# A change to a kernel

A Trainium2 kernel in raw Bass. Each change is traced through the code before it is run; then its result is given, and at the end why.

## The inputs

From the reference program:

~~~python
kernel_name = 'mk_adj_preln_d4_adj_128_38d3dd'
~~~

The reference program's inputs, by name, type and shape:

~~~text
x: float32 [64, 256, 128]
adj: float32 [256, 256]
L0_gnn_b_lin: float32 [256]
L0_gnn_a: float32 [256]
L1_gnn_Wi: float32 [128, 128]
L1_gnn_bi: float32 [128]
L1_gnn_We: float32 [256, 1]
L1_gnn_be: float32 [1]
L1_gnn_Wn: float32 [256, 128]
L1_gnn_bn: float32 [128]
L1_gnn_Wm: float32 [256, 128]
L1_gnn_bm: float32 [128]
L2_gnn_q: float32 [128, 128]
L2_gnn_k: float32 [128, 128]
L2_gnn_v: float32 [128, 128]
L3_gnn_w3_w: float32 [128, 256]
L3_gnn_w3_b: float32 [128]
L3_gnn_u3_w: float32 [128, 128]
L3_gnn_u3_b: float32 [128]
L3_gnn_w4_w: float32 [128, 256]
L3_gnn_w4_b: float32 [128]
L3_gnn_w5_w: float32 [128, 256]
L3_gnn_w5_b: float32 [128]
L3_gnn_u5_w: float32 [128, 128]
L3_gnn_u5_b: float32 [128]
~~~

## The kernel

This version passes the check below. Parts that the changes do not touch are left out, as marked.

~~~python
from contextlib import ExitStack
import concourse.bass as bass
from concourse import mybir
F32 = mybir.dt.float32
ALU = mybir.AluOpType
ACT = mybir.ActivationFunctionType
AXIS = mybir.AxisListType
P = 128
N = 256
NB = N // P
E = 256
EC = E // P
NEG_SLOPE0 = 0.2
MASK_ALPHA1 = 0.005
LN_EPS = 1e-5
STEPS = 5
LOGIT_BOUND2 = 8.0
GROUPS = 4
ROWS = P // GROUPS
LOTS_B = EC * ROWS
LOTS = 2 * LOTS_B
BLOCKS = GROUPS * NB
RING = 8
ROUNDS = LOTS // RING
LEAD = 4
POST = dict(score=5, exp=6, transpose=10, copy=11, aggregate=12, tanh=14, residual=15)
PRE = dict(stats=40, norm=43, transpose=46, copy=48, project=56, evacuate=61)
LN1 = dict(stats=17, norm=20, transpose=22, copy=24)
L1 = dict(project=26, exp=28, elu=29, edge_terms=31, edge_copy=33, tanh=34, mask=36, aggregate=39, agg_copy=42,
          receive=44, recv_exp=46, recv_elu=47, out=50, residual=53)
LN2 = dict(stats=56, norm=59, transpose=68, copy=70)
L2 = dict(project=73, copy=77, scores=80, tanh=84, exp=86, mask=89, aggregate=94, residual=100)
LN3 = dict(stats=2, norm=5, transpose=8, copy=10)
L3_AT, L3_PERIOD = 12, 22
L3 = dict(message=0, copy=2, gates=4, reset=7, update=8, candidate=10, z_gate=12, tanh=13, state=15, transpose=18, back=20)
SRC_COLS = slice(2 * N - 4, 2 * N)
LOADS_COUNT = 24
DVE_CONST_TURNED, DVE_CONST_ALL = 10, 13
VECTOR_BLOCK, SCALAR_BLOCK = 2.63, 3.57
def stage_costs():
    vector, scalar = [0.0] * LOTS, [0.0] * LOTS
    def put(costs, table, at, **stages):
        for name, cost in stages.items():
            costs[at + table[name]] += cost
    for half in (0, LOTS_B):
        put(vector, POST, half, score=7, transpose=1.5, residual=3.4)
        put(scalar, POST, half, exp=10, copy=4.8, tanh=5)
        put(vector, PRE, half, stats=5.5, evacuate=8.5)
        put(scalar, PRE, half, norm=5, copy=2.6, evacuate=4.8)
    for ln in (LN1, LN2, LN3):
        put(vector, ln, 0, stats=11, norm=10 if ln is not LN3 else 0)
        put(scalar, ln, 0, norm=10 if ln is LN3 else 0, copy=4.8)
    put(vector, L1, 0, elu=10, edge_copy=1.3, mask=12, agg_copy=6, recv_elu=10, residual=6)
    put(scalar, L1, 0, exp=5.7, edge_copy=4.8, tanh=14.2, agg_copy=4.8, recv_exp=5.7)
    put(vector, L2, 0, copy=6, mask=11.4, residual=11.8)
    put(scalar, L2, 0, copy=4.8, tanh=9.6, exp=9.5)
    for s in range(STEPS):
        put(vector, L3, L3_AT + s * L3_PERIOD, update=6, state=18)
        put(scalar, L3, L3_AT + s * L3_PERIOD, copy=4.8, reset=5.7, z_gate=5.7, tanh=5.7, back=4.8 if s < STEPS - 1 else 0)
    return vector, scalar
def share_blocks():
    vector, scalar = stage_costs()
    shares, v, s = [], 0.0, 0.0
    for t in range(LOTS):
        n = min(range(1, BLOCKS), key=lambda n: max(v + (BLOCKS - n) * VECTOR_BLOCK, s + n * SCALAR_BLOCK))
        shares.append(n)
        v += (BLOCKS - n) * VECTOR_BLOCK + vector[t]
        s += n * SCALAR_BLOCK + scalar[t]
    return shares
ACT_BLOCKS = share_blocks()
def gnn_stack(nc, x, adj, L0_b, L0_a, L1_Wi, L1_bi, L1_We, L1_be, L1_Wn, L1_bn, L1_Wm, L1_bm, L2_q, L2_k, L2_v,
              L3_w3_w, L3_w3_b, L3_u3_w, L3_u3_b, L3_w4_w, L3_w4_b, L3_w5_w, L3_w5_b, L3_u5_w, L3_u5_b, out):
    BATCHES = x.shape[0]
    PAIRS = BATCHES // 2
    x_rows = x.rearrange("b (r p) d -> b p r d", p=P)
    out_rows = out.rearrange("b (r p) d -> b p r d", p=P)
    class Turn:
        def __init__(self, m=None, it=None):
            self.m, self.it = m, it
            self.has_main = it is not None or m < PAIRS
            self.has_post = [it is not None or 1 <= m <= PAIRS, self.has_main]
            self.has_l12 = it is not None or 1 <= m <= PAIRS
            self.has_l3 = it is not None or m >= 2
            self.pre_next = it is not None or m < PAIRS - 1
        def at(self, per_turn, more):
            if self.it is None:
                return per_turn * self.m + more
            return self.it * per_turn + (2 * per_turn + more)
    def need(eng, sem, value):
        if isinstance(value, int) and value <= 0:
            return
        eng.wait_ge(sem, value)
    def run_turns(eng, body):
        for m in range(2):
            body(Turn(m=m))
        with eng.Fori(0, PAIRS - 3) as it:
            body(Turn(it=it))
        for m in range(PAIRS - 1, PAIRS + 2):
            body(Turn(m=m))
    with ExitStack() as ctx:
        def sb(name, shape):
            return ctx.enter_context(nc.sbuf_tensor(name, shape, F32))
        def bank(name):
            return ctx.enter_context(nc.psum_tensor(name, [P, 512], F32))
        def sem(name):
            return ctx.enter_context(nc.semaphore(name))
        ident = sb("ident", [P, P])
        ones = sb("ones", [P, P])
        eps = sb("eps", [P, 4])
        minus_one = sb("minus_one", [P, 4])
        minus_half = sb("minus_half", [P, 4])
        A = sb("A", [P, NB, N])
        AT = sb("AT", [P, NB, N])
        a_col = sb("a_col", [P, EC])
        a_lin = sb("a_lin", [P, EC])
        a_lin_wide = sb("a_lin_wide", [P, EC, P])
        a_window = sb("a_window", [P, EC, 2 * ROWS - 1])
        b0_col = sb("b0_col", [P, EC])
        w_lin = sb("w_lin", [P, 3])
        w2_lin_wide = sb("w2_lin_wide", [P, P])
        A_bias = sb("A_bias", [P, NB, N])
        maskT = sb("maskT", [P, NB, N])
        maskT_tmp = sb("maskT_tmp", [P, NB, N])
        Wi = sb("Wi", [P, P])
        We = sb("We", [P, 2])
        be = sb("be", [P, 1])
        We_tgt_wide = sb("We_tgt_wide", [P, P])
        Wn = sb("Wn", [P, 2, P])
        Wm = sb("Wm", [P, 2, P])
        bm_half = sb("bm_half", [1, P])
        cols = sb("cols", [P, 7])
        bias3 = sb("bias3", [P, 3])
        raw2 = sb("raw2", [P, 2, P])
        Wv = sb("Wv", [P, P])
        raw3 = sb("raw3", [P, 3, 2 * P])
        rawu = sb("rawu", [P, 2, P])
        turned = sb("turned", [P, 4, P])
        G = sb("G", [P, P])
        W345 = sb("W345", [P, 3, P])
        qT, kT, u3T, u5T_half = (turned[:, n, :] for n in range(4))
# ... lines 141 to 143 left out
        U = sb("U", [P, 2, EC, N])
        V = sb("V", [P, 2, EC, N])
# ... lines 146 to 165 left out
        OUT = sb("OUT", [P, 4, P])
# ... lines 167 to 185 left out
        YT = sb("YT", [P, 2 * N])
        HV = sb("HV", [P, 4, P + 1])
# ... lines 188 to 196 left out
        cand = sb("cand", [P, 2 * N])
        diff = sb("diff", [P, 2 * N])
        gated = sb("gated", [P, 2 * N])
        S = [bank("S0"), bank("S1")]
        V_bank = [bank("V0"), bank("V1")]
        PA, PB = bank("PA"), bank("PB")
        R0, R1 = bank("R0"), bank("R1")
        loaded = sem("loaded")
        gp_const, dve_const, pe_const = sem("gp_const"), sem("dve_const"), sem("pe_const")
        by_dve = [sem(f"by_dve{n}") for n in range(RING)]
        by_act = [sem(f"by_act{n}") for n in range(RING)]
        freed = [sem(f"freed{n}") for n in range(RING)]
        x_loaded, pre_stats, pre_mv, pre_eps, pre_rstd = (sem(n) for n in "x_loaded pre_stats pre_mv pre_eps pre_rstd".split())
        pre_shift, h0_ready, h0T_psum, h0T_ready = (sem(n) for n in "pre_shift h0_ready h0T_psum h0T_ready".split())
        uv_psum, u_ready, v_ready = (sem(n) for n in "uv_psum u_ready v_ready".split())
        max_ready, exp_bias_ready, prob_ready = (sem(n) for n in "max_ready exp_bias_ready prob_ready".split())
        probT_psum, probT_ready, inv_ready, half_inv_ready = (sem(n) for n in "probT_psum probT_ready inv_ready half_inv_ready".split())
        attn_psum, tanh0_ready, x1_ready = (sem(n) for n in "attn_psum tanh0_ready x1_ready".split())
        ln_stats = [sem(f"ln{n}_stats") for n in (1, 2, 3)]
# ... lines 216 to 228 left out
        exp2_ready, weight2_ready, agg2_psum, inv2_ready, x3_ready = (sem(n) for n in "exp2_ready weight2_ready agg2_psum inv2_ready x3_ready".split())
        x3_held, h3_ready = sem("x3_held"), sem("h3_ready")
        m_psum, mT_ready, r_psum, tr_ready, rh_ready, z_psum, tz_ready = (sem(n) for n in "m_psum mT_ready r_psum tr_ready rh_ready z_psum tz_ready".split())
        cand_psum, cand_ready, diff_ready, gated_ready = (sem(n) for n in "cand_psum cand_ready diff_ready gated_ready".split())
        state_ready, state_psum, state_back = (sem(n) for n in "state_ready state_psum state_back".split())
        out_ready, out_stored = sem("out_ready"), sem("out_stored")
        block = ctx.enter_context(nc.Block())
        @block.sync
        def _(sp):
            def load(dst, src):
                sp.dma_start(dst, src, allow_slow_non_contiguous=True).then_inc(loaded, 16)
                count[0] += 1
            count = [0]
            sp.sem_inc(out_stored, 16)
            sp.dma_start(X0[:, 0], x_rows[0]).then_inc(x_loaded, 16)
            load(A[:], adj.rearrange("(r p) j -> p r j", p=P))
            load(a_col[:], L0_a.rearrange("(c p) -> p c", p=P))
            load(b0_col[:], L0_b.rearrange("(c p) -> p c", p=P))
            load(Wi[:], L1_Wi)
            load(We[:], L1_We.rearrange("(c p) o -> p (c o)", p=P))
            load(be[:], L1_be.partition_broadcast(P))
            load(Wn[:], L1_Wn.rearrange("(c p) o -> p c o", p=P))
            load(Wm[:], L1_Wm.rearrange("(c p) o -> p c o", p=P))
            load(bm_half[:], L1_bm.rearrange("(o d) -> o d", o=1))
            for n, b in enumerate((L1_bi, L1_bn, L3_w3_b, L3_w4_b, L3_w5_b, L3_u3_b, L3_u5_b)):
                load(cols[:, n:n + 1], b.rearrange("(p o) -> p o", o=1))
            load(raw2[:, 0], L2_q)
            load(raw2[:, 1], L2_k)
            load(Wv[:], L2_v)
            for n, w in enumerate((L3_w3_w, L3_w4_w, L3_w5_w)):
                load(raw3[:, n], w)
            load(rawu[:, 0], L3_u3_w)
            load(rawu[:, 1], L3_u5_w)
            assert count[0] == LOADS_COUNT, count
            def body(turn):
                for y in range(2):
                    if turn.has_main and (y == 0 or turn.pre_next):
                        need(sp, x1_ready, turn.at(2, y))
                        b = turn.at(2, y + 1)
                        sp.dma_start(X0[:, 1 - y], x_rows[b] if isinstance(b, int) else x_rows[bass.ds(b, 1)].rearrange("o p r d -> (o p) r d")).then_inc(x_loaded, 16)
                if turn.has_l3:
                    sp.wait_ge(out_ready, turn.at(1, -1))
                    for y in range(2):
                        b = turn.at(2, y - 4)
                        dst = out_rows[b] if isinstance(b, int) else out_rows[bass.ds(b, 1)].rearrange("o p r d -> (o p) r d")
                        sp.dma_start(dst, OUT[:, NB * y:NB * y + NB]).then_inc(out_stored, 16)
                if turn.has_l12:
                    sp.wait_ge(x3_ready, turn.at(1, 0))
                    sp.dma_start(X3_held[:], X3[:]).then_inc(x3_held, 16)
            run_turns(sp, body)
            sp.wait_ge(out_stored, 16 * (BATCHES + 1))
        @block.gpsimd
        def _(gp):
            gp.memset(ident[:], 0.0).then_inc(gp_const, 1)
            gp.wait_ge(gp_const, 1)
            gp.affine_select(out=ident[:], in_=ident[:], compare_op=ALU.not_equal, fill=1.0, base=0,
                             pattern=[[-1, P]], channel_multiplier=1).then_inc(gp_const, 1)
            gp.wait_ge(dve_const, 1)
            def norm_factors(mean, var_, with_shift, rstd_, width, sem_in, sem_eps, sem_rstd, value):
                gp.wait_ge(sem_in, value)
                if with_shift:
                    gp.tensor_tensor(with_shift[0], mean, minus_one[:, 0:width], ALU.mult)
                gp.tensor_tensor(var_[1], var_[0], eps[:, 0:width], ALU.add).then_inc(sem_eps, 1)
                gp.wait_ge(sem_eps, value)
                gp.tensor_tensor(rstd_, var_[1], minus_half[:, 0:width], ALU.pow).then_inc(sem_rstd, 1)
                if with_shift:
                    gp.wait_ge(sem_rstd, value)
                    gp.tensor_tensor(with_shift[1], with_shift[0], rstd_, ALU.mult).then_inc(with_shift[2], 1)
            def pre(value):
                norm_factors(mv0[:, :, 0], (mv0[:, :, 1], var0[:]), (minus_mean0[:], shift0[:], pre_shift), rstd0[:], NB,
                             pre_mv, pre_eps, pre_rstd, value)
            def norm(n, turn):
                norm_factors(mv[:, n, :, 0], (mv[:, n, :, 1], var[:, n]),
                             (minus_mean3[:], shift3[:], ln3_shift) if n == 2 else None, rstd[:, n], 4,
                             ln_mv[n], ln_eps[n], ln_rstd[n], turn.at(1, -(n // 2)))
            pre(1)
            def body(turn):
                for t in range(LOTS):
                    y, p = divmod(t, LOTS_B)
                    if p == PRE["stats"] and turn.has_main and (y == 0 or turn.pre_next):
                        pre(turn.at(2, y + 2))
                    for n, (ln, runs) in enumerate(((LN1, turn.has_l12), (LN2, turn.has_l12), (LN3, turn.has_l3))):
                        if t == ln["stats"] and runs:
                            norm(n, turn)
            run_turns(gp, body)
        @block.vector
        def _(dve):
            chain = [1]
            def constant(ins):
                chain[0] += 1
                ins.then_inc(dve_const, 1)
                dve.wait_ge(dve_const, chain[0])
            dve.memset(eps[:], LN_EPS)
            dve.memset(minus_one[:], -1.0)
            dve.memset(minus_half[:], -0.5).then_inc(dve_const, 1)
            dve.memset(ones[:], 1.0)
            dve.memset(HV[:, :, P:P + 1], 1.0)
            constant(dve.memset(a_window[:], 0.0))
            dve.wait_ge(loaded, 16 * LOADS_COUNT)
            dve.tensor_scalar(a_window[:, :, ROWS - 1:ROWS], a_col[:].unsqueeze(2), 1.0 - NEG_SLOPE0, None, ALU.mult)
            constant(dve.tensor_scalar(a_lin[:], a_col[:], NEG_SLOPE0, None, ALU.mult))
            dve.tensor_copy(We_tgt_wide[:], We[:, 1:2].to_broadcast([P, P]))
            dve.tensor_tensor(bias3[:, 0:2], cols[:, 2:4], cols[:, 5:6].to_broadcast([P, 2]), ALU.add)
            dve.tensor_tensor(bias3[:, 2:3], cols[:, 4:5], cols[:, 6:7], ALU.add)
            dve.tensor_scalar(bm_half[:], bm_half[:], 0.5, None, ALU.add)
            constant(dve.tensor_copy(a_lin_wide[:], a_lin[:].unsqueeze(2).to_broadcast([P, EC, P])))
            constant(dve.tensor_scalar(bias3[:, 0:2], bias3[:, 0:2], 0.5, None, ALU.mult))
            dve.wait_ge(pe_const, 1)
            constant(dve.tensor_copy(AT[:], R0[:].rearrange("p (r i) -> p r i", r=NB)))
            constant(dve.tensor_scalar(maskT_tmp[:], AT[:], 0.0, -0.5 * MASK_ALPHA1, ALU.not_equal, ALU.mult))
            constant(dve.tensor_scalar(maskT_tmp[:], maskT_tmp[:], 0.5 * MASK_ALPHA1, None, ALU.add))
            constant(dve.scalar_tensor_tensor(maskT[:], AT[:], 0.5, maskT_tmp[:], ALU.mult, ALU.add))
            dve.wait_ge(pe_const, 2)
            dve.tensor_copy(turned[:, 0:3], R1[:, 0:3 * P].rearrange("p (n k) -> p n k", n=3))
            dve.tensor_scalar(turned[:, 3], R1[:, 3 * P:4 * P], 0.5, None, ALU.mult)
            constant(dve.tensor_copy(W345[:], PB[:, 0:3 * P].rearrange("p (n k) -> p n k", n=3)))
            at_const_ready = chain[0]
            constant(dve.tensor_tensor(W345[:, 0], W345[:, 0], W345[:, 1], ALU.subtract))
            dve.wait_ge(pe_const, 3)
            dve.tensor_copy(G[:], R0[:, 0:P])
            constant(dve.tensor_copy(w_lin[:], R1[:, 0:3]))
            dve.tensor_copy(w2_lin_wide[:], w_lin[:, 1:2].to_broadcast([P, P]))
            constant(dve.tensor_scalar(A_bias[:], A[:], w_lin[:, 2:3], None, ALU.add))
            assert (at_const_ready, chain[0]) == (DVE_CONST_TURNED, DVE_CONST_ALL), (at_const_ready, chain[0])
            def blocks(turn, t):
                y, p = divmod(t, LOTS_B)
                row, c = divmod(p, EC)
                place, rnd = t % RING, t // RING
                need(dve, freed[place], turn.at(ROUNDS, rnd))
                if p == 0:
                    dve.wait_ge(u_ready, turn.at(2, y + 1))
                    dve.wait_ge(v_ready, turn.at(2, y + 1))
                for n in range(BLOCKS - ACT_BLOCKS[t]):
                    g, half = divmod(n, NB)
                    i = half * P + g * ROWS + row
                    last = dve.tensor_scalar(ring[:, place, g, half * N:(half + 1) * N], V[:, y, c],
                                             U[:, y, c, i:i + 1], 0.0, ALU.add, ALU.max)
                last.then_inc(by_dve[place], 1)
            def pre(p, y, value):
                if p == PRE["stats"]:
                    dve.wait_ge(x_loaded, value * 16)
                    for r in range(NB):
                        last = dve.bn_stats(st0[:, r], X0[:, y, r])
                    last.then_inc(pre_stats, 1)
                    dve.wait_ge(pre_stats, value)
                    dve.memset(wait_carrier[:], 0.0)
                    for r in range(NB):
                        last = dve.bn_aggr(mv0[:, r], st0[:, r])
                    last.then_inc(pre_mv, 1)
                if p == PRE["evacuate"]:
                    dve.wait_ge(uv_psum, value)
                    dve.tensor_copy(lin_i[:, y], PA[:, N:N + NB])
                    for c in range(EC):
                        last = dve.tensor_scalar(U[:, y, c], PB[:, c * N:(c + 1) * N], b0_col[:, c:c + 1], None, ALU.add)
                    last.then_inc(u_ready, 1)
            def post(p, y, value, lots_done):
                if p == POST["score"]:
                    dve.wait_ge(freed[RING - 1], lots_done)
                    dve.tensor_reduce(neg_max[:], S[y][:].rearrange("p (r j) -> p r j", r=NB), AXIS.X, ALU.max,
                                      negate=True).then_inc(max_ready, 1)
                    dve.wait_ge(max_ready, value)
                    for r in range(NB):
                        last = dve.scalar_tensor_tensor(exp_bias[:, r:r + 1], neg_max[:, r:r + 1], lin_i[:, y, r:r + 1],
                                                        lin_i[:, y, r:r + 1], ALU.subtract, ALU.add)
                    last.then_inc(exp_bias_ready, 1)
                if p == POST["transpose"]:
                    dve.wait_ge(prob_ready, value)
                    dve.reciprocal(inv_sum[:], row_sum[:]).then_inc(inv_ready, 1)
                    dve.wait_ge(inv_ready, value)
                    dve.tensor_scalar(half_inv[:], inv_sum[:], 0.5, None, ALU.mult).then_inc(half_inv_ready, 1)
                if p == POST["residual"]:
                    dve.wait_ge(tanh0_ready, value)
                    dve.scalar_tensor_tensor(X1[:, NB * y:NB * y + NB], tanh0[:], 0.5, X0[:, y], ALU.mult,
                                             ALU.add).then_inc(x1_ready, 1)
            def norm(t, ln, n, src, pair):
                if t == ln["stats"]:
                    for r in range(4):
# ... lines 406 to 412 left out
                if t == ln["norm"] and n < 2:
# ... lines 414 to 417 left out
                    last.then_inc(ln_normed[n], 1)
            def elu(bank_, bias, exp_, dst, sem_exp, sem_min, sem_out, turn):
                dve.wait_ge(sem_exp, turn.at(1, 0))
                dve.tensor_scalar(exp_[:], exp_[:], 1.0, 1.0, ALU.min, ALU.subtract).then_inc(sem_min, 1)
                dve.wait_ge(sem_min, turn.at(1, 0))
                dve.scalar_tensor_tensor(dst[:], bank_[:], bias, exp_[:], ALU.add, ALU.max).then_inc(sem_out, 1)
            def layer1(t, turn):
                pair = turn.at(1, 0)
# ... lines 426 to 430 left out
                if t == L1["edge_copy"]:
                    dve.wait_ge(edge_psum, pair)
                    dve.tensor_scalar(src_bias[:], PA[:, SRC_COLS], be[:], 0.5, ALU.add, ALU.mult).then_inc(src_ready, 1)
                if t == L1["mask"]:
                    dve.wait_ge(edge_tanh, pair)
# ... lines 436 to 438 left out
                if t == L1["agg_copy"]:
                    dve.wait_ge(agg1_psum, pair)
                    dve.tensor_tensor(selfT[:], xhT[:], S[1][:], ALU.mult).then_inc(selfT_ready, 1)
                if t == L1["recv_elu"]:
                    elu(V_bank[1], cols[:, 1:2], exp1r, recvT, recv_exp, recv_min, recvT_ready, turn)
                if t == L1["residual"]:
                    dve.wait_ge(out1_psum, pair)
                    dve.tensor_tensor(X2[:], S[1][:].rearrange("p (r d) -> p r d", r=4), X1[:],
                                      ALU.add).then_inc(x2_ready, 1)
            def layer2(t, turn):
                pair = turn.at(1, 0)
# ... lines 450 to 452 left out
                if t == L2["copy"]:
                    dve.wait_ge(y_psum, pair)
                    dve.tensor_copy(HV[:, :, 0:P], V_bank[0][:].rearrange("p (r d) -> p r d", r=4)).then_inc(hv_ready, 1)
                if t == L2["mask"]:
                    dve.wait_ge(exp2_ready, pair)
                    dve.tensor_tensor(weight2[:], weight2[:], AT[:].unsqueeze(1).to_broadcast([P, 2, NB, N]),
                                      ALU.mult).then_inc(weight2_ready, 1)
                if t == L2["residual"]:
                    dve.wait_ge(agg2_psum, pair)
# ... lines 462 to 471 left out
            def layer3(t, turn):
# ... lines 473 to 480 left out
                if p == L3["update"]:
                    dve.wait_ge(tr_ready, step)
                    dve.scalar_tensor_tensor(rh[:], tr[:], 1.0, h3T[:], ALU.add, ALU.mult).then_inc(rh_ready, 1)
                if p == L3["state"]:
                    dve.wait_ge(cand_ready, step)
                    dve.tensor_tensor(diff[:], cand[:], h3T[:], ALU.subtract).then_inc(diff_ready, 1)
                    dve.wait_ge(diff_ready, step)
                    dve.wait_ge(tz_ready, step)
                    dve.scalar_tensor_tensor(gated[:], tz[:], 1.0, diff[:], ALU.add, ALU.mult).then_inc(gated_ready, 1)
                    dve.wait_ge(gated_ready, step)
                    dve.scalar_tensor_tensor(h3T[:], gated[:], 0.5, h3T[:], ALU.mult, ALU.add).then_inc(state_ready, 1)
                if p == L3["back"] and s == STEPS - 1:
                    dve.wait_ge(state_psum, step)
                    dve.wait_ge(out_stored, turn.at(32, -48))
                    dve.tensor_tensor(OUT[:], R1[:].rearrange("p (r d) -> p r d", r=4), X3_held[:], ALU.add).then_inc(out_ready, 1)
            for p in sorted(PRE.values()):
                pre(p, 0, 1)
            def body(turn):
                for t in range(LOTS):
                    y, p = divmod(t, LOTS_B)
                    if turn.has_main:
                        blocks(turn, t)
                    if turn.has_post[y]:
                        post(p, 1 - y, turn.at(2, y), turn.at(ROUNDS, y * ROUNDS // 2))
                    if turn.has_main and (y == 0 or turn.pre_next):
                        pre(p, 1 - y, turn.at(2, y + 2))
                    if turn.has_l12:
                        layer1(t, turn)
                        layer2(t, turn)
                    if turn.has_l3:
                        layer3(t, turn)
            run_turns(dve, body)
        @block.scalar
        def _(act):
            def blocks(turn, t):
                y, p = divmod(t, LOTS_B)
                row, c = divmod(p, EC)
                place, rnd = t % RING, t // RING
                need(act, freed[place], turn.at(ROUNDS, rnd))
                if p == 0:
                    act.wait_ge(u_ready, turn.at(2, y + 1))
                for n in range(BLOCKS - ACT_BLOCKS[t], BLOCKS):
                    g, half = divmod(n, NB)
                    i = half * P + g * ROWS + row
                    last = act.activation(ring[:, place, g, half * N:(half + 1) * N], V_bank[y][:, c * N:(c + 1) * N], ACT.Relu,
                                          bias=U[:, y, c, i:i + 1])
                last.then_inc(by_act[place], 1)
            def pre(p, y, value):
                if p == PRE["norm"]:
                    act.wait_ge(pre_shift, value)
                    for r in range(NB):
                        last = act.activation(H0[:, y, r], X0[:, y, r], ACT.Relu, bias=shift0[:, r:r + 1], scale=rstd0[:, r:r + 1])
                    last.then_inc(h0_ready, 1)
                if p == PRE["copy"]:
                    act.wait_ge(h0T_psum, value)
                    act.activation(H0T[:, y], PA[:, 0:N], ACT.Copy).then_inc(h0T_ready, 1)
                if p == PRE["evacuate"]:
                    act.wait_ge(uv_psum, value)
                    act.activation(V[:, y], V_bank[y][:].rearrange("p (c n) -> p c n", c=EC), ACT.Copy).then_inc(v_ready, 1)
            def post(p, y, value):
                if p == POST["exp"]:
                    act.wait_ge(exp_bias_ready, value)
                    for r in range(NB):
                        last = act.activation(prob[:, r], S[y][:, r * N:(r + 1) * N], ACT.Exp, bias=exp_bias[:, r:r + 1],
                                              accum_out=row_sum[:, r:r + 1])
                    last.then_inc(prob_ready, 1)
                if p == POST["copy"]:
                    act.wait_ge(probT_psum, value)
                    act.activation(probT[:], PB[:].rearrange("p (r i) -> p r i", r=NB), ACT.Copy).then_inc(probT_ready, 1)
                if p == POST["tanh"]:
                    act.wait_ge(attn_psum, value)
                    act.wait_ge(half_inv_ready, value)
                    for r in range(NB):
                        last = act.activation(tanh0[:, r], PA[:, r * P:(r + 1) * P], ACT.Tanh, scale=half_inv[:, r:r + 1])
                    last.then_inc(tanh0_ready, 1)
            def layer1(t, turn):
# ... lines 557 to 560 left out
                if t == L1["exp"]:
                    act.wait_ge(xh_psum, pair)
                    act.activation(exp1[:], V_bank[1][:], ACT.Exp, bias=cols[:, 0:1]).then_inc(xh_exp, 1)
                if t == L1["edge_copy"]:
                    act.wait_ge(edge_psum, pair)
# ... lines 566 to 577 left out
                if t == L1["recv_exp"]:
                    act.wait_ge(recv_psum, pair)
                    act.activation(exp1r[:], V_bank[1][:], ACT.Exp, bias=cols[:, 1:2]).then_inc(recv_exp, 1)
            def layer2(t, turn):
                pair = turn.at(1, 0)
# ... lines 583 to 597 left out
            def layer3(t, turn):
# ... lines 599 to 604 left out
                if t == LN3["copy"]:
                    act.wait_ge(hT_psum[2], pair)
                    act.activation(h3T[:], R0[:], ACT.Copy).then_inc(hT_ready[2], 1)
                s, p = divmod(t - L3_AT, L3_PERIOD)
                if not 0 <= s < STEPS:
                    return
                step = turn.at(STEPS, s + 1 - 2 * STEPS)
                if p == L3["copy"]:
                    act.wait_ge(m_psum, step)
                    act.activation(mT[:], R0[:], ACT.Copy).then_inc(mT_ready, 1)
                if p == L3["reset"]:
                    act.wait_ge(r_psum, step)
                    act.activation(tr[:], R1[:], ACT.Tanh, bias=bias3[:, 1:2], scale=0.5).then_inc(tr_ready, 1)
                if p == L3["z_gate"]:
                    act.wait_ge(z_psum, step)
                    act.activation(tz[:], R1[:], ACT.Tanh, bias=bias3[:, 0:1], scale=0.5).then_inc(tz_ready, 1)
                if p == L3["tanh"]:
                    act.wait_ge(cand_psum, step)
                    act.activation(cand[:], R0[:], ACT.Tanh, bias=bias3[:, 2:3]).then_inc(cand_ready, 1)
                if p == L3["back"] and s < STEPS - 1:
                    act.wait_ge(state_psum, step)
                    act.activation(h3[:], R1[:].rearrange("p (r d) -> p r d", r=4), ACT.Copy).then_inc(state_back, 1)
            act.wait_ge(dve_const, DVE_CONST_ALL)
            for p in sorted(PRE.values()):
                pre(p, 0, 1)
            def body(turn):
                for t in range(LOTS):
                    y, p = divmod(t, LOTS_B)
                    if turn.has_main:
                        blocks(turn, t)
                    if turn.has_post[y]:
                        post(p, 1 - y, turn.at(2, y))
                    if turn.has_main and (y == 0 or turn.pre_next):
                        pre(p, 1 - y, turn.at(2, y + 2))
                    if turn.has_l12:
                        layer1(t, turn)
                        layer2(t, turn)
                    if turn.has_l3:
                        layer3(t, turn)
            run_turns(act, body)
        @block.tensor
        def _(pe):
            def mm(dst, lhsT, rhs, start=True, stop=True):
                return pe.matmul(dst, lhsT, rhs, start=start, stop=stop)
            pe.wait_ge(gp_const, 2)
            pe.wait_ge(loaded, 16 * LOADS_COUNT)
            for j in range(NB):
                for i in range(NB):
                    last = pe.transpose(R0[:, j * N + i * P:j * N + (i + 1) * P], A[:, i, j * P:(j + 1) * P], ident[:])
            last.then_inc(pe_const, 1)
            for n, w in enumerate((raw2[:, 0], raw2[:, 1], rawu[:, 0], rawu[:, 1])):
                pe.transpose(R1[:, n * P:(n + 1) * P], w, ident[:])
            for n in range(3):
                for half in range(2):
                    last = mm(PB[:, n * P:(n + 1) * P], raw3[:, n, half * P:(half + 1) * P], ident[:], half == 0, half == 1)
            last.then_inc(pe_const, 1)
            pe.wait_ge(dve_const, DVE_CONST_TURNED)
            mm(R0[:, 0:P], qT, kT)
            for j in range(2):
                for c in range(EC):
                    mm(R1[:, j:j + 1], A[:, c, j * P:(j + 1) * P], a_lin[:, c:c + 1], c == 0, c == EC - 1)
            for c in range(EC):
                last = mm(R1[:, 2:3], a_lin_wide[:, c], b0_col[:, c:c + 1], c == 0, c == EC - 1)
            last.then_inc(pe_const, 1)
            pe.wait_ge(dve_const, DVE_CONST_ALL)
            def lot(turn, t):
                y, p = divmod(t, LOTS_B)
                row, c = divmod(p, EC)
                place, rnd = t % RING, t // RING
                if p == 0:
                    need(pe, prob_ready, turn.at(2, y - 1))
                    if y == 0:
                        need(pe, x3_ready, turn.at(1, -1))
                    elif turn.has_l12:
                        pe.wait_ge(x2_ready, turn.at(1, 0))
                    pe.wait_ge(h0T_ready, turn.at(2, y + 1))
                    pe.matmul(S[y][:].rearrange("p (r j) -> p r j", r=NB), w2_lin_wide[:],
                              H0T[:, y].unsqueeze(1).to_broadcast([P, NB, N]), start=True, stop=False,
                              skip_group_check=True)
                    pe.matmul(S[y][:].rearrange("p (r j) -> p r j", r=NB), ident[:], A_bias[:], start=False, stop=False,
                              skip_group_check=True)
                pe.wait_ge(by_dve[place], turn.at(ROUNDS, rnd + 1))
                pe.wait_ge(by_act[place], turn.at(ROUNDS, rnd + 1))
                for g in range(GROUPS):
                    last = pe.matmul(S[y][g * ROWS:(g + 1) * ROWS, :], a_window[:, c, ROWS - 1 - row:2 * ROWS - 1 - row],
                                     ring[:, place, g], start=False, stop=p == LOTS_B - 1, skip_group_check=True)
                last.then_inc(freed[place], 1)
            def pre(p, y, value, bank_read=None):
                if p == PRE["transpose"]:
                    pe.wait_ge(h0_ready, value)
                    for r in range(NB):
                        last = pe.transpose(PA[:, r * P:(r + 1) * P], H0[:, y, r], ident[:])
                    last.then_inc(h0T_psum, 1)
                if p == PRE["project"]:
                    pe.wait_ge(h0T_ready, value)
                    if bank_read is not None:
                        pe.wait_ge(*bank_read)
                    for r in range(NB):
                        mm(PA[:, N + r:N + r + 1], H0T[:, y, r * P:(r + 1) * P], w_lin[:, 0:1])
                    for j, bank_ in enumerate((PB, V_bank[y])):
                        for c in range(EC):
                            last = mm(bank_[:, c * N:(c + 1) * N], AT[:, j, c * P:(c + 1) * P], H0T[:, y])
                    last.then_inc(uv_psum, 1)
            def post(p, y, value):
                if p == POST["transpose"]:
                    pe.wait_ge(prob_ready, value)
                    for j in range(NB):
                        for i in range(NB):
                            last = pe.transpose(PB[:, j * N + i * P:j * N + (i + 1) * P], prob[:, i, j * P:(j + 1) * P], ident[:])
                    last.then_inc(probT_psum, 1)
                if p == POST["aggregate"]:
                    pe.wait_ge(probT_ready, value)
                    for i in range(NB):
                        for j in range(NB):
                            last = mm(PA[:, i * P:(i + 1) * P], probT[:, j, i * P:(i + 1) * P], H0[:, y, j], j == 0, j == NB - 1)
                    last.then_inc(attn_psum, 1)
            def turn_blocks(n, bank_):
                for r in range(4):
                    last = pe.transpose(bank_[:, r * P:(r + 1) * P], h3[:, r] if n == 2 else normed[:, n, r], ident[:])
                last.then_inc(hT_psum[n], 1)
            def layer1(t, turn):
# ... lines 726 to 729 left out
                if t == L1["project"]:
                    pe.wait_ge(hT_ready[0], pair)
                    mm(V_bank[1][:], Wi[:], h1T[:]).then_inc(xh_psum, 1)
                if t == L1["edge_terms"]:
                    pe.wait_ge(xhT_ready, pair)
# ... lines 735 to 750 left out
                if t == L1["receive"]:
                    pe.wait_ge(aggT_ready, pair)
                    mm(V_bank[1][:], Wn[:, 0], aggT[:], True, False)
                    pe.wait_ge(selfT_ready, pair)
                    mm(V_bank[1][:], Wn[:, 1], selfT[:], False, True).then_inc(recv_psum, 1)
                if t == L1["out"]:
                    pe.wait_ge(recvT_ready, pair)
# ... lines 758 to 790 left out
            def layer3(t, turn):
# ... lines 792 to 808 left out
                if p == L3["gates"]:
                    pe.wait_ge(mT_ready, step)
                    mm(R1[:], W345[:, 1], mT[:], True, False)
                    mm(R1[:], u3T, h3T[:], False, True).then_inc(r_psum, 1)
                    mm(R0[:], W345[:, 2], mT[:], True, False)
                if p == L3["candidate"]:
                    pe.wait_ge(tr_ready, step)
                    pe.matmul(R1[:], W345[:, 0], mT[:], start=False, stop=True, skip_group_check=True).then_inc(z_psum, 1)
                    pe.wait_ge(rh_ready, step)
                    mm(R0[:], u5T_half, rh[:], False, True).then_inc(cand_psum, 1)
                if p == L3["transpose"]:
                    pe.wait_ge(state_ready, step)
                    pe.wait_ge(tz_ready, step)
                    for n in range(4):
                        last = pe.transpose(R1[:, n * P:(n + 1) * P], h3T[:, n * P:(n + 1) * P], ident[:])
                    last.then_inc(state_psum, 1)
            for p in sorted(PRE.values()):
                pre(p, 0, 1)
            def body(turn):
                for t in range(LOTS):
                    if turn.has_main:
                        lot(turn, t)
                    t += LEAD
                    if t >= LOTS:
                        continue
                    y, p = divmod(t, LOTS_B)
                    if turn.has_post[y]:
                        post(p, 1 - y, turn.at(2, y))
                    if turn.has_main and (y == 0 or turn.pre_next):
                        pre(p, 1 - y, turn.at(2, y + 2), (x3_ready if y else recvT_ready, turn.at(1, 0)) if turn.has_l12 else None)
                    if turn.has_l12:
                        layer1(t, turn)
                        layer2(t, turn)
                    if turn.has_l3:
                        layer3(t, turn)
            run_turns(pe, body)
_INS = ["x", "adj", "L0_gnn_b_lin", "L0_gnn_a", "L1_gnn_Wi", "L1_gnn_bi", "L1_gnn_We", "L1_gnn_be", "L1_gnn_Wn",
# ... lines 846 to 848 left out
def kernel(**inputs):
# ... lines 850 to 854 left out
    for name in _INS:
        a = np.ascontiguousarray(inputs[name])
        arrays[f"in_{name}"] = a
        args.append(nc.dram_tensor(f"in_{name}", a.shape, mybir.dt.from_np(a.dtype), kind="ExternalInput").ap())
    out = nc.dram_tensor("out", inputs["x"].shape, F32, kind="ExternalOutput").ap()
# ... lines 860 to 863 left out
~~~

## The check

Each version is built for the chip and then run in the instruction-level simulator with its race detector on. The run must end, and the outputs must be finite and agree with the reference within bounds. A version can fail by a data race, a semaphore race, a deadlock, NaN or inf, wrong values, a read of memory that it has not written, or a refusal by the build. The simulator fills memory that was never written with NaN and refuses most reads of bytes that still belong to an earlier tile.

## Change 1, to the kernel above

~~~diff
--- before.py
+++ after.py
@@ -34,8 +34,10 @@
 L3_AT, L3_PERIOD = 12, 22
 L3 = dict(message=0, copy=2, gates=4, reset=7, update=8, candidate=10, z_gate=12, tanh=13, state=15, transpose=18, back=20)
 SRC_COLS = slice(2 * N - 4, 2 * N)
-LOADS_COUNT = 24
-DVE_CONST_TURNED, DVE_CONST_ALL = 10, 13
+LOADS0, LOADS_REST = 3, 21
+SETUP_REST = dict(vector_raw=12, transpose=14, vector_turned=20, product=24, vector_product=30, ready=34)
+DVE_CONST_A_LIN, DVE_CONST_ALL = 4, 7
+DVE_REST_TURNED, DVE_REST_ALL = 6, 7
 VECTOR_BLOCK, SCALAR_BLOCK = 2.63, 3.57
 def stage_costs():
     vector, scalar = [0.0] * LOTS, [0.0] * LOTS
@@ -203,6 +205,7 @@
         R0, R1 = bank("R0"), bank("R1")
         loaded = sem("loaded")
         gp_const, dve_const, pe_const = sem("gp_const"), sem("dve_const"), sem("pe_const")
+        loaded_rest, dve_rest_const, pe_rest_const = sem("loaded_rest"), sem("dve_rest_const"), sem("pe_rest_const")
         by_dve = [sem(f"by_dve{n}") for n in range(RING)]
         by_act = [sem(f"by_act{n}") for n in range(RING)]
         freed = [sem(f"freed{n}") for n in range(RING)]
@@ -235,15 +238,13 @@
         block = ctx.enter_context(nc.Block())
         @block.sync
         def _(sp):
-            def load(dst, src):
-                sp.dma_start(dst, src, allow_slow_non_contiguous=True).then_inc(loaded, 16)
-                count[0] += 1
-            count = [0]
+            def load(dst, src, done=loaded_rest):
+                sp.dma_start(dst, src, allow_slow_non_contiguous=True).then_inc(done, 16)
             sp.sem_inc(out_stored, 16)
             sp.dma_start(X0[:, 0], x_rows[0]).then_inc(x_loaded, 16)
-            load(A[:], adj.rearrange("(r p) j -> p r j", p=P))
-            load(a_col[:], L0_a.rearrange("(c p) -> p c", p=P))
-            load(b0_col[:], L0_b.rearrange("(c p) -> p c", p=P))
+            load(A[:], adj.rearrange("(r p) j -> p r j", p=P), loaded)
+            load(a_col[:], L0_a.rearrange("(c p) -> p c", p=P), loaded)
+            load(b0_col[:], L0_b.rearrange("(c p) -> p c", p=P), loaded)
             load(Wi[:], L1_Wi)
             load(We[:], L1_We.rearrange("(c p) o -> p (c o)", p=P))
             load(be[:], L1_be.partition_broadcast(P))
@@ -259,11 +260,12 @@
                 load(raw3[:, n], w)
             load(rawu[:, 0], L3_u3_w)
             load(rawu[:, 1], L3_u5_w)
-            assert count[0] == LOADS_COUNT, count
             def body(turn):
                 for y in range(2):
                     if turn.has_main and (y == 0 or turn.pre_next):
                         need(sp, x1_ready, turn.at(2, y))
+                        if turn.m == 0 and y == 0:
+                            sp.wait_ge(pre_stats, 1)
                         b = turn.at(2, y + 1)
                         sp.dma_start(X0[:, 1 - y], x_rows[b] if isinstance(b, int) else x_rows[bass.ds(b, 1)].rearrange("o p r d -> (o p) r d")).then_inc(x_loaded, 16)
                 if turn.has_l3:
@@ -313,43 +315,43 @@
             run_turns(gp, body)
         @block.vector
         def _(dve):
-            chain = [1]
-            def constant(ins):
-                chain[0] += 1
-                ins.then_inc(dve_const, 1)
-                dve.wait_ge(dve_const, chain[0])
-            dve.memset(eps[:], LN_EPS)
-            dve.memset(minus_one[:], -1.0)
-            dve.memset(minus_half[:], -0.5).then_inc(dve_const, 1)
-            dve.memset(ones[:], 1.0)
-            dve.memset(HV[:, :, P:P + 1], 1.0)
-            constant(dve.memset(a_window[:], 0.0))
-            dve.wait_ge(loaded, 16 * LOADS_COUNT)
-            dve.tensor_scalar(a_window[:, :, ROWS - 1:ROWS], a_col[:].unsqueeze(2), 1.0 - NEG_SLOPE0, None, ALU.mult)
-            constant(dve.tensor_scalar(a_lin[:], a_col[:], NEG_SLOPE0, None, ALU.mult))
-            dve.tensor_copy(We_tgt_wide[:], We[:, 1:2].to_broadcast([P, P]))
-            dve.tensor_tensor(bias3[:, 0:2], cols[:, 2:4], cols[:, 5:6].to_broadcast([P, 2]), ALU.add)
-            dve.tensor_tensor(bias3[:, 2:3], cols[:, 4:5], cols[:, 6:7], ALU.add)
-            dve.tensor_scalar(bm_half[:], bm_half[:], 0.5, None, ALU.add)
-            constant(dve.tensor_copy(a_lin_wide[:], a_lin[:].unsqueeze(2).to_broadcast([P, EC, P])))
-            constant(dve.tensor_scalar(bias3[:, 0:2], bias3[:, 0:2], 0.5, None, ALU.mult))
-            dve.wait_ge(pe_const, 1)
-            constant(dve.tensor_copy(AT[:], R0[:].rearrange("p (r i) -> p r i", r=NB)))
-            constant(dve.tensor_scalar(maskT_tmp[:], AT[:], 0.0, -0.5 * MASK_ALPHA1, ALU.not_equal, ALU.mult))
-            constant(dve.tensor_scalar(maskT_tmp[:], maskT_tmp[:], 0.5 * MASK_ALPHA1, None, ALU.add))
-            constant(dve.scalar_tensor_tensor(maskT[:], AT[:], 0.5, maskT_tmp[:], ALU.mult, ALU.add))
-            dve.wait_ge(pe_const, 2)
-            dve.tensor_copy(turned[:, 0:3], R1[:, 0:3 * P].rearrange("p (n k) -> p n k", n=3))
-            dve.tensor_scalar(turned[:, 3], R1[:, 3 * P:4 * P], 0.5, None, ALU.mult)
-            constant(dve.tensor_copy(W345[:], PB[:, 0:3 * P].rearrange("p (n k) -> p n k", n=3)))
-            at_const_ready = chain[0]
-            constant(dve.tensor_tensor(W345[:, 0], W345[:, 0], W345[:, 1], ALU.subtract))
-            dve.wait_ge(pe_const, 3)
-            dve.tensor_copy(G[:], R0[:, 0:P])
-            constant(dve.tensor_copy(w_lin[:], R1[:, 0:3]))
-            dve.tensor_copy(w2_lin_wide[:], w_lin[:, 1:2].to_broadcast([P, P]))
-            constant(dve.tensor_scalar(A_bias[:], A[:], w_lin[:, 2:3], None, ALU.add))
-            assert (at_const_ready, chain[0]) == (DVE_CONST_TURNED, DVE_CONST_ALL), (at_const_ready, chain[0])
+            def constant(ins, step, done=dve_const):
+                ins.then_inc(done, 1)
+                dve.wait_ge(done, step)
+            def setup_layer0():
+                constant(dve.memset(a_window[:], 0.0), 2)
+                dve.wait_ge(loaded, 16 * LOADS0)
+                dve.tensor_scalar(a_window[:, :, ROWS - 1:ROWS], a_col[:].unsqueeze(2), 1.0 - NEG_SLOPE0, None, ALU.mult)
+                constant(dve.tensor_scalar(a_lin[:], a_col[:], NEG_SLOPE0, None, ALU.mult), 3)
+                constant(dve.tensor_copy(a_lin_wide[:], a_lin[:].unsqueeze(2).to_broadcast([P, EC, P])), DVE_CONST_A_LIN)
+                dve.wait_ge(pe_const, 1)
+                constant(dve.tensor_copy(AT[:], R0[:].rearrange("p (r i) -> p r i", r=NB)), 5)
+                dve.wait_ge(pe_const, 2)
+                constant(dve.tensor_copy(w_lin[:], R1[:, 0:3]), 6)
+                dve.tensor_copy(w2_lin_wide[:], w_lin[:, 1:2].to_broadcast([P, P]))
+                constant(dve.tensor_scalar(A_bias[:], A[:], w_lin[:, 2:3], None, ALU.add), DVE_CONST_ALL)
+            def setup_rest(t):
+                if t == SETUP_REST["vector_raw"]:
+                    dve.wait_ge(loaded_rest, 16 * LOADS_REST)
+                    dve.memset(ones[:], 1.0)
+                    dve.memset(HV[:, :, P:P + 1], 1.0)
+                    dve.tensor_copy(We_tgt_wide[:], We[:, 1:2].to_broadcast([P, P]))
+                    dve.tensor_scalar(bm_half[:], bm_half[:], 0.5, None, ALU.add)
+                    dve.tensor_tensor(bias3[:, 0:2], cols[:, 2:4], cols[:, 5:6].to_broadcast([P, 2]), ALU.add)
+                    constant(dve.tensor_tensor(bias3[:, 2:3], cols[:, 4:5], cols[:, 6:7], ALU.add), 1, dve_rest_const)
+                    constant(dve.tensor_scalar(bias3[:, 0:2], bias3[:, 0:2], 0.5, None, ALU.mult), 2, dve_rest_const)
+                    constant(dve.tensor_scalar(maskT_tmp[:], AT[:], 0.0, -0.5 * MASK_ALPHA1, ALU.not_equal, ALU.mult), 3, dve_rest_const)
+                    constant(dve.tensor_scalar(maskT_tmp[:], maskT_tmp[:], 0.5 * MASK_ALPHA1, None, ALU.add), 4, dve_rest_const)
+                    dve.scalar_tensor_tensor(maskT[:], AT[:], 0.5, maskT_tmp[:], ALU.mult, ALU.add)
+                if t == SETUP_REST["vector_turned"]:
+                    dve.wait_ge(pe_rest_const, 1)
+                    dve.tensor_copy(turned[:, 0:3], R1[:, 0:3 * P].rearrange("p (n k) -> p n k", n=3))
+                    dve.tensor_scalar(turned[:, 3], R1[:, 3 * P:4 * P], 0.5, None, ALU.mult)
+                    constant(dve.tensor_copy(W345[:], R0[:, 0:3 * P].rearrange("p (n k) -> p n k", n=3)), 5, dve_rest_const)
+                    constant(dve.tensor_tensor(W345[:, 0], W345[:, 0], W345[:, 1], ALU.subtract), DVE_REST_TURNED, dve_rest_const)
+                if t == SETUP_REST["vector_product"]:
+                    dve.wait_ge(pe_rest_const, 2)
+                    constant(dve.tensor_copy(G[:], R0[:, 0:P]), DVE_REST_ALL, dve_rest_const)
             def blocks(turn, t):
                 y, p = divmod(t, LOTS_B)
                 row, c = divmod(p, EC)
@@ -493,13 +495,19 @@
                     dve.wait_ge(state_psum, step)
                     dve.wait_ge(out_stored, turn.at(32, -48))
                     dve.tensor_tensor(OUT[:], R1[:].rearrange("p (r d) -> p r d", r=4), X3_held[:], ALU.add).then_inc(out_ready, 1)
-            for p in sorted(PRE.values()):
-                pre(p, 0, 1)
+            dve.memset(eps[:], LN_EPS)
+            dve.memset(minus_one[:], -1.0)
+            dve.memset(minus_half[:], -0.5).then_inc(dve_const, 1)
+            pre(PRE["stats"], 0, 1)
+            setup_layer0()
+            pre(PRE["evacuate"], 0, 1)
             def body(turn):
                 for t in range(LOTS):
                     y, p = divmod(t, LOTS_B)
                     if turn.has_main:
                         blocks(turn, t)
+                    if turn.m == 0:
+                        setup_rest(t)
                     if turn.has_post[y]:
                         post(p, 1 - y, turn.at(2, y), turn.at(ROUNDS, y * ROUNDS // 2))
                     if turn.has_main and (y == 0 or turn.pre_next):
@@ -624,7 +632,6 @@
                 if p == L3["back"] and s < STEPS - 1:
                     act.wait_ge(state_psum, step)
                     act.activation(h3[:], R1[:].rearrange("p (r d) -> p r d", r=4), ACT.Copy).then_inc(state_back, 1)
-            act.wait_ge(dve_const, DVE_CONST_ALL)
             for p in sorted(PRE.values()):
                 pre(p, 0, 1)
             def body(turn):
@@ -632,6 +639,9 @@
                     y, p = divmod(t, LOTS_B)
                     if turn.has_main:
                         blocks(turn, t)
+                    if turn.m == 0 and t == SETUP_REST["ready"]:
+                        act.wait_ge(loaded_rest, 16 * LOADS_REST)
+                        act.wait_ge(dve_rest_const, DVE_REST_ALL)
                     if turn.has_post[y]:
                         post(p, 1 - y, turn.at(2, y))
                     if turn.has_main and (y == 0 or turn.pre_next):
@@ -646,27 +656,34 @@
         def _(pe):
             def mm(dst, lhsT, rhs, start=True, stop=True):
                 return pe.matmul(dst, lhsT, rhs, start=start, stop=stop)
-            pe.wait_ge(gp_const, 2)
-            pe.wait_ge(loaded, 16 * LOADS_COUNT)
-            for j in range(NB):
-                for i in range(NB):
-                    last = pe.transpose(R0[:, j * N + i * P:j * N + (i + 1) * P], A[:, i, j * P:(j + 1) * P], ident[:])
-            last.then_inc(pe_const, 1)
-            for n, w in enumerate((raw2[:, 0], raw2[:, 1], rawu[:, 0], rawu[:, 1])):
-                pe.transpose(R1[:, n * P:(n + 1) * P], w, ident[:])
-            for n in range(3):
-                for half in range(2):
-                    last = mm(PB[:, n * P:(n + 1) * P], raw3[:, n, half * P:(half + 1) * P], ident[:], half == 0, half == 1)
-            last.then_inc(pe_const, 1)
-            pe.wait_ge(dve_const, DVE_CONST_TURNED)
-            mm(R0[:, 0:P], qT, kT)
-            for j in range(2):
+            def setup_layer0():
+                pe.wait_ge(gp_const, 2)
+                pe.wait_ge(loaded, 16 * LOADS0)
+                for j in range(NB):
+                    for i in range(NB):
+                        last = pe.transpose(R0[:, j * N + i * P:j * N + (i + 1) * P], A[:, i, j * P:(j + 1) * P], ident[:])
+                last.then_inc(pe_const, 1)
+                pe.wait_ge(dve_const, DVE_CONST_A_LIN)
+                for j in range(2):
+                    for c in range(EC):
+                        mm(R1[:, j:j + 1], A[:, c, j * P:(j + 1) * P], a_lin[:, c:c + 1], c == 0, c == EC - 1)
                 for c in range(EC):
-                    mm(R1[:, j:j + 1], A[:, c, j * P:(j + 1) * P], a_lin[:, c:c + 1], c == 0, c == EC - 1)
-            for c in range(EC):
-                last = mm(R1[:, 2:3], a_lin_wide[:, c], b0_col[:, c:c + 1], c == 0, c == EC - 1)
-            last.then_inc(pe_const, 1)
-            pe.wait_ge(dve_const, DVE_CONST_ALL)
+                    last = mm(R1[:, 2:3], a_lin_wide[:, c], b0_col[:, c:c + 1], c == 0, c == EC - 1)
+                last.then_inc(pe_const, 1)
+            def setup_rest(t):
+                if t == SETUP_REST["transpose"]:
+                    pe.wait_ge(loaded_rest, 16 * LOADS_REST)
+                    for n, w in enumerate((raw2[:, 0], raw2[:, 1], rawu[:, 0], rawu[:, 1])):
+                        pe.transpose(R1[:, n * P:(n + 1) * P], w, ident[:])
+                    for n in range(3):
+                        for half in range(2):
+                            last = mm(R0[:, n * P:(n + 1) * P], raw3[:, n, half * P:(half + 1) * P], ident[:], half == 0, half == 1)
+                    last.then_inc(pe_rest_const, 1)
+                if t == SETUP_REST["product"]:
+                    pe.wait_ge(dve_rest_const, DVE_REST_TURNED)
+                    mm(R0[:, 0:P], qT, kT).then_inc(pe_rest_const, 1)
+                if t == SETUP_REST["ready"]:
+                    pe.wait_ge(dve_rest_const, DVE_REST_ALL)
             def lot(turn, t):
                 y, p = divmod(t, LOTS_B)
                 row, c = divmod(p, EC)
@@ -822,8 +839,10 @@
                     for n in range(4):
                         last = pe.transpose(R1[:, n * P:(n + 1) * P], h3T[:, n * P:(n + 1) * P], ident[:])
                     last.then_inc(state_psum, 1)
-            for p in sorted(PRE.values()):
-                pre(p, 0, 1)
+            setup_layer0()
+            pre(PRE["transpose"], 0, 1)
+            pe.wait_ge(dve_const, DVE_CONST_ALL)
+            pre(PRE["project"], 0, 1)
             def body(turn):
                 for t in range(LOTS):
                     if turn.has_main:
@@ -832,6 +851,8 @@
                     if t >= LOTS:
                         continue
                     y, p = divmod(t, LOTS_B)
+                    if turn.m == 0:
+                        setup_rest(t)
                     if turn.has_post[y]:
                         post(p, 1 - y, turn.at(2, y))
                     if turn.has_main and (y == 0 or turn.pre_next):
~~~

### Trace

1. Hunks in order.
- Constants: `LOADS0, LOADS_REST = 3, 21`, the `SETUP_REST` lots 12, 14, 20, 24, 30 and 34, and new step constants for `dve_const` and `dve_rest_const`.
- Three new semaphores: `loaded_rest`, `dve_rest_const`, `pe_rest_const`.
- sync: `load` takes a target semaphore. A, a_col and b0_col go to `loaded`, the rest to `loaded_rest`. A `pre_stats` wait precedes the first X0[:, 1] load.
- vector: setup is split into `setup_layer0` and `setup_rest(t)`. W345 is now read from R0, formerly PB.
- vector prologue: memsets, stats, layer-0 setup, evacuate; `setup_rest` follows `blocks` in turn 0.
- scalar: the `dve_const` wait is removed; two waits are added at t=34 of turn 0.
- tensor: the same split, with the raw3 products in R0. The prologue becomes setup, transpose, wait for 7, project. `setup_rest` is called with the shifted t.

2. Load counts. `loaded` gets 3 × 16 = 48, and the waits ask for 48. `loaded_rest` gets Wi, We, be, Wn, Wm, bm_half (6), cols (7), raw2 (2), Wv (1), raw3 (3), rawu (2), in all 21, or 336. Every wait asks for the full total, so no partial mixture of DMA increments can meet it. The Trainium skill's DMA page says that only the full count means landed data, and these waits keep to that.

3. x_loaded. Could the second X0 load help meet DVE's `wait_ge(x_loaded, 16)`? In turn 0, y=0, `need(sp, x1_ready, 0)` emits nothing, but `sp.wait_ge(pre_stats, 1)` now stands before the DMA. `pre_stats` rises only after bn_stats, which sits behind the wait for 16. The third load waits for x1_ready 1, raised at t=64+15, and DVE passes x_loaded 32 at t=40. The increments are ordered with the waits.

4. dve_const by hand. The minus_half memset gives 1, a_window memset 2, a_lin 3, a_lin_wide 4, AT 5, w_lin 6, A_bias 7. Each `constant` waits for its own number. `gp.wait_ge(dve_const, 1)` covers eps and minus_one, which precede minus_half on the strict FIFO vector queue. PE waits for 4 before reading a_lin and a_lin_wide. The a_window column is rewritten after the wait for 2 and is finished by 3. w2_lin_wide has no increment of its own but stands before A_bias, so 7 covers it.

5. Prologue deadlock? PE needs gp_const 2, which GpSimd reaches before waiting on DVE, and `loaded` 48. DVE needs x_loaded 16 first, then pe_const 1 (A transposes) and pe_const 2 (R1 products, needing dve_const 4). DVE reaches 4 before it waits for pe_const 1. GpSimd makes pre_shift from pre_mv 1, ACT makes h0_ready, and PE transposes H0 into PA. ACT then copies H0T. PE waits for 7 and h0T_ready 1, projects, and raises uv_psum 1. DVE has finished `setup_layer0` by then and evacuates. No cycle appears.

6. Prologue PSUM. While DVE reads R0 into AT, PE writes R1. DVE reads R1 into w_lin after pe_const 2, while PE goes on to PA. ACT reads PA[:, 0:N] after h0T_psum, and PE writes PA[:, N:N+2] only after h0T_ready. PB and V_bank[0] have no setup user now. Each R1 column group finishes before the next start, so the zero-region clearing costs no partial sum.

7. Removed scalar wait. What did it guard? ACT's prologue reads shift0 and rstd0 (pre_shift, issued after GpSimd's wait on pre_rstd), X0 (ordered through pre_stats and pre_mv), PA (h0T_psum) and V_bank[0] (uv_psum). Its lots read U behind u_ready. None is a setup constant. cols is read in layer1 and bias3 in layer3, from turns 1 and 2, behind the t=34 waits for 336 and 7.

8. dve_rest_const. bias3[:, 2:3] gives 1, with bias3[:, 0:2] earlier in the same queue; scaling 2, maskT_tmp 3 and 4. maskT has no increment, W345 copy gives 5, subtraction 6, G 7. The later waits for 5 onward also cover maskT, since DVE completes in order. ones, HV's last column, We_tgt_wide and bm_half precede step 1. AT was waited for at dve_const 5. be is covered by DVE's own wait for 336 at t=12.

9. R0 and R1 in turn 0. PE's lot-14 part runs in iteration 10 after `lot(10)`. Has DVE finished reading both banks? PE waited for dve_const 7, above both AT (5) and w_lin (6). PE transposes four matrices into R1[:, 0:512] and three products into R0[:, 0:384], each product's two matmuls adjacent; the increment sits on the last. DVE at t=20 waits for pe_rest_const 1. PE's next R0 write, `mm(R0[:, 0:P], qT, kT)`, waits for 6, above the W345 read and both `turned` writes. DVE reads R0 into G after pe_rest_const 2. has_l3 is false until m=2, and PE's wait for 7 precedes any turn-1 work.

10. Ring deadlock? DVE at t=20 has produced lot 20, and PE needs only iteration 10 to raise pe_rest_const 1. PE in iteration 20 has done lot 20 and waits for 6, which DVE raises at t=20 after `blocks`. PE in iteration 30 waits for 7, and DVE raises that at t=30 once iteration 20's product is done. ACT stops at t=34 after its own blocks, while DVE's t=30 requires freed for lot 22, whose ACT share is issued already. The waits all point backwards. With LEAD=4, shifted t covers 4 to 127, so 14, 24 and 34 all occur; `turn.m` is None in the loop, so nothing repeats.

11. Lots in turn 0. `lot(0)` reads A_bias, w2_lin_wide and a_window behind PE's wait for 7. The next write of PB and PA comes through turn 0's `pre` at p=46 and 56. DVE's evacuation precedes its `blocks(0)`, and PE takes by_dve[0] in `lot(0)`, so those reads are over.

12. Consumers of ones, HV, G, W345, maskT and Wn lie partly in left-out lines of layer1, layer2 and layer3. Those functions run only for has_l12 (m ≥ 1) or has_l3 (m ≥ 2), so the turn-0 waits precede them on PE, ACT and DVE. The three added semaphores look small beside the 256 on the core, of which some are reserved, though the whole count is not printed. Operand shapes and types match the removed instructions.

13. Weighing. No fault was found. The riskiest new access is the reuse of R0 and R1 inside turn 0, closed by `pe.wait_ge(dve_const, DVE_CONST_ALL)`, `pe.wait_ge(dve_rest_const, DVE_REST_TURNED)` and PE's wait at `ready`. Next is ACT without its initial wait, closed by pre_shift and the t=34 waits. The forecast is a pass; the residual risk lies in unprinted lines.

Verdict before the run: it passes the check (chance of passing: 88 in 100).

### Result

The version passed the check.

## Why change 1 passed

A near version failed with a semaphore race:

~~~text
SemaphoreRace: SP (I-78) increments semaphore 131:x_loaded from 16 to 32 and is not ordered after DVE (I-296)'s wait for it >= 16, which can be met by SP (I-53) (incremented it to 16) and also by this update: on hardware the wait may pass after either.
~~~

From that version to this one:

~~~diff
--- before.py
+++ after.py
@@ -265,4 +265,6 @@
                     if turn.has_main and (y == 0 or turn.pre_next):
                         need(sp, x1_ready, turn.at(2, y))
+                        if turn.m == 0 and y == 0:
+                            sp.wait_ge(pre_stats, 1)
                         b = turn.at(2, y + 1)
                         sp.dma_start(X0[:, 1 - y], x_rows[b] if isinstance(b, int) else x_rows[bass.ds(b, 1)].rearrange("o p r d -> (o p) r d")).then_inc(x_loaded, 16)
~~~

The easiest place to break is the start of turn 0. The prologue issues the X0[:, 0] load, which takes `x_loaded` to 16, and the body then issues the X0[:, 1] load on the same semaphore. At m=0, y=0, `need(sp, x1_ready, turn.at(2, y))` has value 0 and emits nothing. The line that holds is `sp.wait_ge(pre_stats, 1)`. DVE raises `pre_stats` only from bn_stats, behind its wait for `x_loaded` >= 16, so the increment to 32 follows that wait.

The near version lacks exactly this wait. Its message names SP's update from 16 to 32 and DVE's wait for 16, which either update may meet. The checker's rule comes from the message. The skill's DMA page gives the chip's side: two DMAs in flight on one semaphore can fill a count before the first has fully landed, so bn_stats could read stale X0. That harm is not run on a chip.

The same two loads stand in the passing kernel without the wait. No printed line orders the two loads there; likely what kept the checker quiet is that DVE's wait for `x_loaded` stands after the whole setup, behind its wait for the full `loaded` total, whose loads follow the X0[:, 0] load on the same queue. The change moves `pre(PRE["stats"], 0, 1)` ahead of the setup.

The rest holds through full-total load waits and DVE's own step numbers before R0 and R1 are reused.

The trace in hindsight. The forecast was right. Step 3 decided it: `need` emits nothing at value 0, and `sp.wait_ge(pre_stats, 1)` orders the second load, which is the very line the near version lacks. Step 13 ranked the reuse of R0 and R1 as the riskiest access, whereas the near run shows the `x_loaded` line as the one that was needed. The pass settles, for the simulator, the doubts about the total number of semaphores and about the order of waits at lots 12 to 34. Step 12 rested partly on left-out lines of layer1, layer2 and layer3, though the guards `has_l12` and `has_l3` are printed.

To carry over. When a consumer's wait on a DMA semaphore moves earlier in a prologue, check that the next DMA on that semaphore that the wait does not count is issued only after a signal raised behind that wait or after the increments that the wait counts, unless an earlier wait of the consumer already covers those increments; check this above all on the first trip, where `need` for value 0 emits nothing.
